# Transformer layer: cross-attention, self-attention, GELU MLP and block-quantised feed-forward

A Trainium2 kernel in raw Bass, and a series of changes to it. Each change is traced through the code, then its result is given.

Five phases run one after another and pass their results through DRAM tensors such as `q_all`, `attT`, `y2`, `x2` and `wq_ff`. In each phase every engine has its own instruction stream, and the streams are ordered only by counting semaphores that start at `START` and rise by fixed amounts per item, tile or piece. In `split_matmul` TensorE multiplies operands split into a high and a low part and sums the three products listed in `CUTS`; ScalarE writes most of the high parts and evaluates the table functions, while VectorE and GpSimd write low parts, reductions and sums. In `cross_phase` the projections and row maxima of item i + 1 are computed while item i is scored, exponentiated and weighted. In `ffn_phase` a tile passes through software-pipelined steps, and the down projection accumulates eleven column blocks of `hT` into `bank[7]`.

## The inputs

The reference program's inputs, by name, type and shape:

~~~text
x: float32 [16, 128, 512]
ctx_1024: float32 [16, 2048, 512]
L0_xattn_wq: float32 [512, 512]
L0_xattn_bq: float32 [512]
L0_xattn_wk: float32 [512, 512]
L0_xattn_bk: float32 [512]
L0_xattn_wv: float32 [512, 512]
L0_xattn_bv: float32 [512]
L0_xattn_wo: float32 [512, 512]
L0_xattn_bo: float32 [512]
L0_attn_ln1_scale: float32 [512]
L0_attn_ln1_bias: float32 [512]
L0_attn_wq: float32 [512, 16, 32]
L0_attn_wk: float32 [512, 16, 32]
L0_attn_wv: float32 [512, 16, 32]
L0_attn_wo: float32 [16, 32, 512]
L0_attn_ln2_scale: float32 [512]
L0_attn_ln2_bias: float32 [512]
L0_attn_w1: float32 [512, 2048]
L0_attn_b1: float32 [2048]
L0_attn_w2: float32 [2048, 512]
L0_attn_b2: float32 [512]
L0_ffn_w_gate: float32 [1408, 512]
L0_ffn_w_up: float32 [1408, 512]
L0_ffn_w_down: float32 [512, 1408]
~~~

## The kernel

This version passes the check below. Parts that the changes do not touch are left out, as marked.

~~~python
import numpy as np
import concourse.bass as bass
from concourse import mybir
from contextlib import ExitStack
F32 = mybir.dt.float32
F32R = mybir.dt.float32r
ACT = mybir.ActivationFunctionType
ALU = mybir.AluOpType
AX = mybir.AxisListType
P = 128
B, S, D = 16, 128, 512
KEYS = 2048
NH, DH = 16, 32
DC = D // P
HG = P // DH
KC = 512
NKC = KEYS // KC
KT = KEYS // P
TPC = KC // P
MT = 4
START = 1
CUTS = ((0, 0), (0, 1), (1, 0))
class Scope:
    def __init__(self, nc, stack, tag):
        self.nc, self.stack, self.tag, self.sems = nc, stack, tag, []
        stack.callback(lambda: nc.clear_and_free_semaphores(self.sems))
    def sb(self, name, shape, dtype=F32):
        return self.stack.enter_context(self.nc.sbuf_tensor(f"{self.tag}_{name}", shape, dtype))
    def ps(self, name, shape):
        return self.stack.enter_context(self.nc.psum_tensor(f"{self.tag}_{name}", shape, F32))
    def sem(self, name):
        self.sems.append(self.nc.alloc_semaphore(f"{self.tag}_{name}"))
        return self.sems[-1]
    def block(self):
        with self.nc.Block() as first:
            @first.gpsimd
            def _(pool):
                for sem in self.sems:
                    pool.sem_inc(sem, START)
        return self.stack.enter_context(self.nc.Block())
def looped(nc, eng, start, end):
    return nc.Fori(start, end, engines=[eng.engine], hint_back_edge=True)
def split_matmul(pe, out, lhs, rhs, first=True, last=True):
    for n, (a, b) in enumerate(CUTS):
        mm = pe.matmul(out, lhs[a], rhs[b], start=first and n == 0, stop=last and n == 2)
    return mm
NORM_LINKS = 6
# ... lines 48 to 59 left out
def q_phase(nc, x, wq, bq, ident, q_all):
    scale = float(DH) ** -0.5
    with ExitStack() as stack:
# ... lines 63 to 86 left out
        NM = B // MT
# ... lines 88 to 90 left out
            def load_x(m):
                for j in range(MT):
                    sp.dma_start(x_t[:, j], x_v[m][:, j]).then_inc(x_loaded[j], 16)
            def store_q(m):
                for g in range(DC):
                    sp.wait_ge(q_ready, START + m * DC + (g + 1))
                    sp.dma_start(q_v[m][g], q_out[:, g % 2]).then_inc(stored[g % 2], 16)
# ... lines 98 to 109 left out
        def _(pool):
            pool.memset(half[:], -0.5).then_inc(half_set, 1)
            pool.wait_ge(half_set, START + 1)
            with looped(nc, pool, 0, NM) as m:
                pool.wait_ge(var_ready, START + m * MT + MT)
                pool.tensor_tensor(rstd[:], st[:, :, 9], half[:], ALU.pow).then_inc(rstd_ready, 1)
# ... lines 116 to 136 left out
        def _(dve):
            def stats(m):
                dve.wait_ge(rstd_ready, START + m)
                for j in range(MT):
                    dve.wait_ge(x_loaded[j], START + m * 16 + 16)
                    norm_stats(dve, x_t[:, j], st[:, j], 1e-5, chain, START + m * MT * NORM_LINKS + j * NORM_LINKS,
                               var_ready)
            def normalise(m):
                dve.wait_ge(rstd_ready, START + m + 1)
                dve.wait_ge(turned, START + m * MT)
                for j in range(MT):
                    dve.tensor_scalar(y_t[:, j], x_t[:, j], st[:, j, 8:9], rstd[:, j:j + 1],
                                      ALU.subtract, ALU.mult).then_inc(y_ready, 1)
            def macro(m, last=False):
                for j in range(MT):
                    dve.wait_ge(yT_hi, START + m * MT + (j + 1))
                    hi = yT[0][:, :, j * S:(j + 1) * S]
                    dve.tensor_tensor(yT[1][:, :, j * S:(j + 1) * S], tr[:, j].rearrange("p (c s) -> p c s", c=DC),
                                      hi.bitcast(F32), ALU.subtract).then_inc(yT_ready, 1)
                if not last:
                    stats(m + 1)
                    normalise(m + 1)
# ... lines 159 to 184 left out
def await_count(eng, sem, value):
    if not isinstance(value, int) or value > 0:
        eng.wait_ge(sem, START + value)
def cross_phase(nc, ctx, wk, bk, wv, bv, ident, q_all, attT):
    NS = NKC * DC
    ADDS = NS - DC
# ... lines 191 to 197 left out
    with ExitStack() as stack:
# ... lines 199 to 239 left out
        def rows(j):
            return slice(j * DH, (j + 1) * DH)
        def cols(n, m):
            return slice(n * m, (n + 1) * m)
        def add_up(eng, i, s):
            eng.wait_ge(exped, START + i * NS + (s + 1))
            eng.wait_ge(summed, START + i * NS + s)
            eng.tensor_tensor(pairs[:], probsT[:, s % 2, :, 0:2], probsT[:, s % 2, :, 2:4], ALU.add).then_inc(paired, 1)
            eng.wait_ge(paired, START + i * NS + (s + 1))
            if s < DC:
                eng.wait_ge(den_done, START + i)
                eng.tensor_tensor(total[:, s], pairs[:, :, 0], pairs[:, :, 1], ALU.add).then_inc(summed, 1)
            else:
                eng.wait_ge(added, START + i * ADDS + (s - DC))
                eng.tensor_tensor(part[:], pairs[:, :, 0], pairs[:, :, 1], ALU.add).then_inc(summed, 1)
                eng.wait_ge(summed, START + i * NS + (s + 1))
                eng.tensor_tensor(total[:, s % DC], total[:, s % DC], part[:], ALU.add).then_inc(added, 1)
        block = sc.block()
        @block.sync
        def _(sp):
            def load_ctx(n, c):
                await_count(sp, ctx_ready, n * NKC + c)
                sp.dma_start(ctx_raw[:], ctx[n][c]).then_inc(ctx_loaded, 16)
            def load_q_max(n):
                await_count(sp, m_done, n * NS)
                sp.dma_start(q_max[:], q_all[n].rearrange("g p s -> p g s")).then_inc(q_max_loaded, 16)
            def load_q(i):
                await_count(sp, scored, i * NS)
                sp.dma_start(q_t[:], q_all[i].rearrange("g p s -> p g s")).then_inc(q_loaded, 16)
            def store(i):
                sp.wait_ge(out_ready, START + (i + 1))
                sp.dma_start(attT[i], out_t[:]).then_inc(stored, 16)
            def macro(i, ahead=True):
                load_ctx(i + 1, 1)
                load_q_max(i + 1)
                load_ctx(i + 1, 2)
                load_ctx(i + 1, 3)
                if ahead:
                    load_ctx(i + 2, 0)
                load_q(i + 1)
                store(i)
            sp.dma_start(probsT[:, 0].rearrange("p j t s -> p (j t s)"), wk.rearrange("p c n -> p (c n)")).then_inc(loaded, 16)
            load_ctx(0, 0)
            load_q_max(0)
# ... lines 284 to 287 left out
            with looped(nc, sp, 0, B - 2) as i:
                macro(i)
            macro(B - 2, ahead=False)
            store(B - 1)
            sp.wait_ge(stored, START + 16 * B)
        @block.gpsimd
        def _(pool):
            def split_ctx(n, c):
                pool.wait_ge(ctx_loaded, START + (n * NKC + c + 1) * 16)
                await_count(pool, v_done, n * KT + (c - 1) * TPC)
                pool.tensor_tensor(ctx_t[0][:, c % 2], ctx_raw[:], one[:].to_broadcast([P, DC, KC]),
                                   ALU.mult).then_inc(ctx_hi, 1)
                pool.wait_ge(ctx_hi, START + n * NKC + (c + 1))
                pool.tensor_tensor(ctx_t[1][:, c % 2], ctx_raw[:], ctx_t[0][:, c % 2].bitcast(F32),
                                   ALU.subtract).then_inc(ctx_ready, 1)
            def add_bias(i):
                pool.wait_ge(normed, START + (i + 1))
                pool.wait_ge(stored, START + i * 16)
                pool.tensor_tensor(out_t[:].rearrange("p (g s) -> p g s", g=DC),
                                   recip[:].rearrange("p (g s) -> p g s", g=DC),
                                   bv_t[:].rearrange("p (g o) -> p g o", o=1).to_broadcast([P, DC, S]),
                                   ALU.add).then_inc(out_ready, 1)
            def macro(i, ahead=True):
                for s in range(NS):
                    add_up(pool, i, s)
                    if s in (1, 5, 9):
                        split_ctx(i + 1, (s + 3) // 4)
                    if ahead and s == 13:
                        split_ctx(i + 2, 0)
                add_bias(i)
            pool.memset(one[:], 1.0).then_inc(set_up, 1)
            pool.memset(ones[:], 1.0).then_inc(set_up, 1)
            pool.memset(shift_in[:], 0.0).then_inc(set_up, 1)
            pool.wait_ge(set_up, START + 3)
            for c in range(NKC):
                split_ctx(0, c)
            split_ctx(1, 0)
            pool.wait_ge(loaded, START + 16 * 5)
            with looped(nc, pool, 0, B - 2) as i:
                macro(i)
            macro(B - 2, ahead=False)
            add_bias(B - 1)
        @block.scalar
        def _(act):
            def item(n, kind, c, t):
                if kind == "k":
                    act.wait_ge(k_done, START + n * NS + (c * DC + t + 1))
                    act.activation(k_t[:, t, cols(c, KC)], proj[:, t % 2], ACT.Identity,
                                   bias=bk_t[:, t:t + 1]).then_inc(k_ready, 1)
                else:
                    act.wait_ge(v_done, START + n * KT + (c * TPC + t + 1))
                    act.activation(v_t[:, c * TPC + t, :], proj[:, t % 2], ACT.Copy).then_inc(v_ready, 1)
            def exp(i, s):
                act.wait_ge(scored, START + i * NS + (s + 1))
                act.wait_ge(pv_done, START + i * NS + max(s - 1, 0))
                act.wait_ge(paired, START + i * NS + max(s - 1, 0))
                act.activation(probsT[:, s % 2].rearrange("p j t s -> p (j t s)"),
                               scores[:].rearrange("p j n -> p (j n)"), ACT.Exp).then_inc(exped, 1)
            def copy_shift(n):
                act.wait_ge(turned, START + (n + 1))
                act.activation(shift[:], scores[:, 0, 0:S], ACT.Copy).then_inc(shift_ready, 1)
            def macro(i, own=True):
                copy_shift(i)
                item(i, "v", NKC - 1, TPC - 1)
                for s in range(NS):
                    exp(i, s)
                    if own:
                        for it in items(s):
                            item(i + 1, *it)
                if own:
                    for v in range(TPC - 1):
                        item(i + 1, "v", NKC - 1, v)
            act.dma_start(total[:].rearrange("p g j s -> p (g j s)"), wv.rearrange("p c n -> p (c n)")).then_inc(loaded, 16)
            act.dma_start(bk_t[:], bk).then_inc(loaded, 16)
            act.dma_start(bv_t[:], bv).then_inc(loaded, 16)
            act.dma_start(id_t[:], ident).then_inc(loaded, 16)
            act.wait_ge(loaded, START + 16 * 5)
            for raw, w in ((probsT[:, 0].rearrange("p j t s -> p (j t s)"), wk_t), (total[:].rearrange("p g j s -> p (g j s)"), wv_t)):
                act.activation(w[0][:].rearrange("p c n -> p (c n)"), raw, ACT.Copy).then_inc(w_hi, 1)
# ... lines 367 to 376 left out
        def _(dve):
            def maximum(n, m):
                c, g = divmod(m, DC)
                dve.wait_ge(m_done, START + n * NS + (m + 1))
                dve.tensor_reduce(maxima[:, c, cols(g, HG)], scores[:], AX.X, ALU.max).then_inc(maxed, 1)
            def negate(n):
                dve.wait_ge(maxed, START + n * NS + NS)
                dve.tensor_reduce(neg_max[:], maxima[:].rearrange("p c h -> p h c"), AX.X, ALU.max,
                                  negate=True).then_inc(negated, 1)
                dve.wait_ge(negated, START + (n + 1))
                await_count(dve, turned, n)
                by_row = neg_max[:].rearrange("p (g j) -> p j g", g=DC)
                slots = shift_in[:].rearrange("p (j r) -> p j r", r=DH)
                dve.tensor_copy(slots[:, :, 0:2 * DC:2].bitcast(F32R), by_row).then_inc(shift_cols, 1)
                dve.wait_ge(shift_cols, START + 2 * n + 1)
                dve.tensor_tensor(slots[:, :, 1:2 * DC:2], by_row, slots[:, :, 0:2 * DC:2],
                                  ALU.subtract).then_inc(shift_cols, 1)
            def normalise(i):
                dve.wait_ge(den_done, START + (i + 1))
                dve.wait_ge(out_ready, START + i)
                dve.reciprocal(recip[:], den[:].rearrange("p g s -> p (g s)")).then_inc(recip_ready, 1)
                dve.wait_ge(recip_ready, START + (i + 1))
                dve.tensor_tensor(recip[:], acc[:].rearrange("p g s -> p (g s)"), recip[:],
                                  ALU.mult).then_inc(normed, 1)
            def macro(i):
                for m in range(NS):
                    maximum(i + 1, m)
                negate(i + 1)
                normalise(i)
            for k, (raw, w) in enumerate(((probsT[:, 0].rearrange("p j t s -> p (j t s)"), wk_t),
                                          (total[:].rearrange("p g j s -> p (g j s)"), wv_t))):
                dve.wait_ge(w_hi, START + k + 1)
                dve.tensor_tensor(w[1][:].rearrange("p c n -> p (c n)"), raw,
                                  w[0][:].rearrange("p c n -> p (c n)").bitcast(F32), ALU.subtract).then_inc(w_ready, 1)
            for g in range(DC):
                dve.tensor_reduce(pick_col[:, g:g + 1], id_t[:].rearrange("p (j r) -> p j r", r=DH)[:, :, 2 * g:2 * g + 2],
                                  AX.XY, ALU.add).then_inc(picked, 1)
                dve.wait_ge(picked, START + 2 * g + 1)
                dve.tensor_copy(pick[:, g], pick_col[:, g:g + 1].to_broadcast([P, P])).then_inc(picked, 1)
            dve.wait_ge(set_up, START + 3)
            for c in range(NKC):
                for g in range(DC):
                    maximum(0, c * DC + g)
# ... lines 420 to 426 left out
        def _(pe):
            def item(n, kind, c, t):
                if kind == "k":
                    if t == 0:
                        pe.wait_ge(ctx_ready, START + n * NKC + (c + 1))
                    if t >= 2:
                        pe.wait_ge(k_ready, START + n * NS + (c * DC + t - 1))
                    else:
                        await_count(pe, v_ready, n * KT + ((c - 1) * TPC + t + 3))
                    for d in range(DC):
                        mm = split_matmul(pe, proj[:, t % 2], [w[:, d, cols(t, P)] for w in wk_t],
                                          [x[:, c % 2, d] for x in ctx_t], d == 0, d == DC - 1)
                    mm.then_inc(k_done, 1)
                else:
                    if t >= 2:
                        pe.wait_ge(v_ready, START + n * KT + (c * TPC + t - 1))
                    else:
                        pe.wait_ge(k_ready, START + n * NS + (c * DC + t + 3))
                    for d in range(DC):
                        if (c, t, d) == (NKC - 1, TPC - 1, DC - 1):
                            turn(n)
                        mm = split_matmul(pe, proj[:, t % 2], [x[:, c % 2, d, cols(t, P)] for x in ctx_t],
                                          [w[:, d] for w in wv_t], d == 0, d == DC - 1)
                    mm.then_inc(v_done, 1)
            def top(n, m):
                c, g = divmod(m, DC)
                pe.wait_ge(k_ready, START + n * NS + (m + 1))
                if m == 0:
                    pe.wait_ge(q_max_loaded, START + (n + 1) * 16)
                for j in range(HG):
                    mm = pe.matmul(scores[:, j], q_max[rows(j), g], k_t[rows(j), g, cols(c, KC)], start=True, stop=True)
                mm.then_inc(m_done, 1)
# ... lines 459 to 472 left out
            def weigh(i, s):
                c, g = divmod(s, DC)
                pe.wait_ge(exped, START + i * NS + (s + 1))
                if s == 0:
                    pe.wait_ge(normed, START + i)
                if g == 0:
                    pe.wait_ge(v_ready, START + i * KT + (c + 1) * TPC)
                for t in range(TPC):
                    for j in range(HG):
# ... lines 482 to 484 left out
            def denominators(i):
                pe.wait_ge(added, START + (i + 1) * ADDS)
                pe.wait_ge(recip_ready, START + i)
                for j in range(HG):
                    mm = pe.matmul(den[rows(j)], ones[:], total[:, :, j], start=True, stop=True)
                mm.then_inc(den_done, 1)
            def turn(n):
                pe.wait_ge(shift_cols, START + 2 * n + 2)
                pe.transpose(scores[:, 0, 0:P], shift_in[:], id_t[:]).then_inc(turned, 1)
            def macro(i, own=True):
                item(i, "v", NKC - 1, TPC - 1)
                for s in range(NS):
                    if own and s > DC:
                        pe.wait_ge(maxed, START + (i + 1) * NS + (s - DC))
                    elif s:
                        pe.wait_ge(exped, START + i * NS + s)
                    score(i, s)
                    if s:
                        weigh(i, s - 1)
                    todo = items(s) if own else []
                    for it in todo[:1]:
                        item(i + 1, *it)
                    if own and s >= DC:
                        pe.wait_ge(exped, START + i * NS + (s + 1))
                        top(i + 1, s - DC)
                    for it in todo[1:]:
                        item(i + 1, *it)
                weigh(i, NS - 1)
                if own:
                    for v in range(TPC):
                        m = NS - DC + v
                        pe.wait_ge(maxed, START + (i + 1) * NS + m)
                        top(i + 1, m)
                        if v < TPC - 1:
                            item(i + 1, "v", NKC - 1, v)
                denominators(i)
            pe.wait_ge(w_ready, START + 2)
            pe.wait_ge(picked, START + 2 * DC)
            pe.wait_ge(set_up, START + 3)
            for c in range(NKC):
                for g in range(DC):
                    item(0, "k", c, g)
                for v in range(TPC):
                    if c < NKC - 1 or v < TPC - 1:
                        item(0, "v", c, v)
                    await_count(pe, maxed, c * DC + v)
                    top(0, c * DC + v)
            with looped(nc, pe, 0, B - 1) as i:
                macro(i)
            macro(B - 1, own=False)
PRODUCT_ORDER = (2, 3, 0, 1)
UNROLL = 4
class Tile:
    def __init__(self, n, k):
        self.n, self.k = n, k
    def back(self, d):
        return Tile(self.n + (self.k - d) // UNROLL, (self.k - d) % UNROLL)
    def count(self, per=1, plus=0):
        return self.n * (UNROLL * per) + (self.k * per + plus)
    def ring(self, n):
        return self.k % n
    def exists(self):
        return not isinstance(self.n, int) or 0 <= self.n < B // UNROLL
# ... lines 548 to 555 left out
def self_phase(nc, att, x, wo, bo, ln1, w_qkv, wo2, ln2, ident, resid, y2):
    eps_k = 0.001
    with ExitStack() as stack:
# ... lines 559 to 611 left out
        def weights_behind(s):
            if isinstance(s.n, int) and s.n == 0 and s.k < 2:
                return ((1, 2, 3), (4,))[s.k]
            return ()
# ... lines 616 to 618 left out
            def load_weights(n):
                await_count(sp, w_ready, n - 1)
                sp.dma_start(w_raw[:, n % 2], weights[n]).then_inc(wload[n % 2], 16)
# ... lines 622 to 644 left out
        def _(pool):
# ... lines 646 to 652 left out
            def rsqrt(k, s):
                pool.wait_ge(var[k], START + s.count(plus=1))
                pool.tensor_tensor(rstd[:, k:k + 1], st[:, k, 9:10], half[:], ALU.pow).then_inc(rstd_ready[k], 1)
            def step(s):
                if s.exists():
                    pool.wait_ge(x_loaded[s.ring(2)], START + s.back(s.ring(2)).count(8, 16))
                    await_count(pool, x1_ready, s.count(plus=-1))
                    pool.tensor_tensor(xbo[:, s.ring(2)], x_t[:, s.ring(2)], rows["bo"][:],
                                       ALU.add).then_inc(xbo_ready, 1)
                if s.exists():
                    rsqrt(0, s)
                    pool.wait_ge(u_ready, START + s.count(plus=1))
                    pool.tensor_tensor(xu[:, s.k], x1[:], u[:, s.k], ALU.add).then_inc(xu_ready, 1)
                    rsqrt(1, s)
                    pool.wait_ge(yn_ready, START + s.count(plus=1))
                    pool.tensor_tensor(ys[:], yn[:], rows["s1"][:], ALU.mult).then_inc(ys_ready, 1)
                    pool.wait_ge(ys_ready, START + s.count(plus=1))
                    await_count(pool, t2, s.count(plus=-1))
                    pool.tensor_tensor(y[:, s.ring(2)], ys[:], rows["b1"][:], ALU.add).then_inc(y_ready, 1)
                e = s.back(3)
                if e.exists():
# ... lines 674 to 677 left out
                    await_count(pool, z_stored[e.ring(2)], e.back(e.ring(2)).count(8))
                    pool.tensor_tensor(z_out[:, e.ring(2)], zs[:], rows["b2"][:], ALU.add).then_inc(z_ready, 1)
            pipeline(nc, pool, step, 3)
        @block.scalar
        def _(act):
            def weights_hi(n):
                act.wait_ge(wload[n % 2], START + 16 * (n // 2 + 1))
                act.activation(w_t[n][0][:], w_raw[:, n % 2], ACT.Copy).then_inc(w_hi, 1)
# ... lines 686 to 714 left out
            def stats(k, src, s):
                norm_stats(dve, src, st[:, k], 1e-5 if k == 0 else 1e-6, linked[k], START + s.count(NORM_LINKS),
                           var[k])
            def normalise(k, dst, src, s, done):
                dve.wait_ge(rstd_ready[k], START + s.count(plus=1))
                dve.tensor_scalar(dst, src, st[:, k, 8:9], rstd[:, k:k + 1], ALU.subtract,
                                  ALU.mult).then_inc(done, 1)
            def weights_lo(n):
                dve.wait_ge(w_hi, START + n + 1)
                dve.tensor_tensor(w_t[n][1][:], w_raw[:, n % 2], w_t[n][0][:].bitcast(F32), ALU.subtract)\
                    .then_inc(w_ready, 1)
# ... lines 726 to 797 left out
        def _(pe):
            pe.wait_ge(rows_loaded, START + 96)
            pe.wait_ge(set_up, START + 4)
            def transposes(dst, src, done):
                for c in range(DC):
                    mm = pe.transpose(dst[:, c * P:(c + 1) * P], src[:, c * P:(c + 1) * P], id_t[:])
                mm.then_inc(done, 1)
# ... lines 805 to 820 left out
            def step(s):
# ... lines 822 to 845 left out
                if e.exists():
                    pe.wait_ge(anT_hi, START + e.count(plus=1))
                    pe.wait_ge(anT_lo, START + e.count(plus=1))
                    pe.wait_ge(x1_ready, START + (s.count(plus=1) if s.exists() else B))
                    if not s.exists():
                        await_count(pe, r_ready, e.count())
# ... lines 852 to 878 left out
HID = 2048
FT = HID // P
FF = 1408
BLOCK = 16
WCOLS = 3 * FF * D // P
QW = 384
QPIECES = WCOLS // QW
QPER = QPIECES // (B // MT)
QLINKS = 8
def in_blocks(a):
    return a.rearrange("p (b k) -> p b k", k=BLOCK)
def spread(a, nb):
    return a[:, 0:nb].rearrange("p (b k) -> p b k", k=1).to_broadcast([P, nb, BLOCK])
def block_scales(dve, src, sc4, width, chain, before):
    nb = width // BLOCK
    amax, scl, rec, rec_less = (a[:, 0:nb] for a in sc4)
    dve.tensor_reduce(amax, in_blocks(src), AX.X, ALU.max, apply_absolute_value=True).then_inc(chain, 1)
    dve.wait_ge(chain, before + 1)
    dve.tensor_scalar(scl, amax, 1.0 / 6.0, 1e-12, ALU.mult, ALU.max).then_inc(chain, 1)
    dve.wait_ge(chain, before + 2)
    dve.reciprocal(rec, scl).then_inc(chain, 1)
    dve.wait_ge(chain, before + 3)
    dve.tensor_scalar(rec_less, rec, 1.0 - 2.0 ** -23, None, ALU.mult).then_inc(chain, 1)
def to_grid(dve, z, mag, chain, before, done):
    dve.tensor_scalar(mag.bitcast(mybir.dt.int32), z.bitcast(mybir.dt.int32), 0x7F800000, None,
                      ALU.bitwise_and).then_inc(chain, 1)
    dve.wait_ge(chain, before + 1)
    dve.tensor_scalar(mag, mag, 1.0, None, ALU.max).then_inc(chain, 1)
    dve.wait_ge(chain, before + 2)
    dve.scalar_tensor_tensor(out=z, in0=mag, scalar=1.5 * 2.0 ** 22, in1=z, op0=ALU.mult,
                             op1=ALU.add).then_inc(chain, 1)
    dve.wait_ge(chain, before + 3)
    dve.scalar_tensor_tensor(out=z, in0=mag, scalar=-1.5 * 2.0 ** 22, in1=z, op0=ALU.mult,
                             op1=ALU.add).then_inc(done, 1)
def quantise(dve, dst, src, mag, sc4, width, chain, before, rounded, rounded_before):
    nb = width // BLOCK
# ... lines 915 to 921 left out
def mlp_phase(nc, y2, w1, b1, w2, b2, ident, w_ff, resid, x2, wq_ff):
    with ExitStack() as stack:
# ... lines 924 to 946 left out
        NM = B // MT
        y_v, r_v, x2_v = (a.rearrange("(m j) s d -> m s j d", j=MT) for a in (y2, resid, x2))
        ff_loaded, ff_stored = [[sc.sem(f"ff_{n}{k}") for k in range(2)] for n in ("loaded", "stored")]
        q_chain, rounded, ff_ready = sc.sem("q_chain"), sc.sem("rounded"), sc.sem("ff_ready")
        ff_v, ffq_v = (a.rearrange("p (m q n) -> m q p n", m=NM, q=QPER) for a in (w_ff, wq_ff))
        def weight_halves(f):
            cols = slice(f * P, (f + 1) * P)
            return [(w_raw[:, f % 2, 0].rearrange("p (c n) -> p c n", c=DC), [w[:, :, cols] for w in w1_t]),
                    (w_raw[:, f % 2, 1], [w[:, f] for w in w2_t])]
        block = sc.block()
        @block.sync
        def _(sp):
            def load_weights(f):
                await_count(sp, w_ready, 2 * (f - 1))
                sp.dma_start(w_raw[:, f % 2, 0].rearrange("p (c n) -> p c n", c=DC), w1[f]).then_inc(w_loaded[f % 2], 16)
                sp.dma_start(w_raw[:, f % 2, 1], w2[:, f]).then_inc(w_loaded[f % 2], 16)
            def macro(m, first=False, last=False):
                if not first:
                    sp.wait_ge(out_ready, START + m * MT)
                    sp.dma_start(r_t[:], r_v[m]).then_inc(r_loaded, 16)
                    sp.dma_start(x2_v[m - 1], out_t[:]).then_inc(stored, 16)
                for f in range(FT):
                    if first and f + 2 < FT:
                        load_weights(f + 2)
                    if f < QPER:
                        await_count(sp, ff_ready, m * QPER + max(f - 1, 0))
                        sp.dma_start(ff_src[:, f % 2], ff_v[m][f]).then_inc(ff_loaded[f % 2], 16)
                    if f == 1 and not last:
                        sp.wait_ge(turned, START + m * MT + MT)
                        sp.dma_start(y_t[:], y_v[m + 1]).then_inc(y_loaded, 16)
                    if 1 <= f <= QPER:
                        sp.wait_ge(ff_ready, START + m * QPER + f)
                        sp.dma_start(ffq_v[m][f - 1], ff_dst[:, (f - 1) % 2]).then_inc(ff_stored[(f - 1) % 2], 16)
            sp.dma_start(id_t[:], ident).then_inc(loaded, 16)
            load_weights(0)
            sp.dma_start(y_t[:], y_v[0]).then_inc(y_loaded, 16)
            sp.dma_start(b1_t[:], b1).then_inc(loaded, 16)
            load_weights(1)
            sp.dma_start(b2_t[:], b2.to_broadcast([P, D])).then_inc(loaded, 16)
            sp.dma_start(r_t[:], r_v[0]).then_inc(r_loaded, 16)
            macro(0, first=True)
            with looped(nc, sp, 1, NM - 1) as m:
                macro(m)
            macro(NM - 1, last=True)
            sp.wait_ge(out_ready, START + NM * MT)
            sp.dma_start(x2_v[NM - 1], out_t[:]).then_inc(stored, 16)
            sp.wait_ge(stored, START + 16 * NM)
            for k in range(2):
                sp.wait_ge(ff_stored[k], START + 16 * NM * ((QPER + 1 - k) // 2))
        @block.gpsimd
        def _(pool):
            for f in range(FT):
                for n, (raw, w) in enumerate(weight_halves(f)):
                    pool.wait_ge(w_hi, START + 2 * f + n + 1)
                    pool.tensor_tensor(w[1], raw, w[0].bitcast(F32), ALU.subtract).then_inc(w_ready, 1)
            pool.wait_ge(loaded, START + 48)
            with looped(nc, pool, 0, NM) as m:
                pool.wait_ge(r_loaded, START + m * 16 + 16)
                for j in range(MT):
                    pool.tensor_tensor(r_t[:, j], r_t[:, j], b2_t[:], ALU.add).then_inc(rb_ready, 1)
        @block.scalar
        def _(act):
            def split_weights(f):
                act.wait_ge(w_loaded[f % 2], START + 32 * (f // 2 + 1))
                for raw, w in weight_halves(f):
                    act.activation(w[0], raw, ACT.Copy).then_inc(w_hi, 1)
            def input_hi(m, j):
                act.wait_ge(turned, START + m * MT + (j + 1))
                act.activation(yT[0][:, :, j * S:(j + 1) * S], tr[:, j % 2].rearrange("p (c s) -> p c s", c=DC),
                               ACT.Copy).then_inc(yT_hi, 1)
            def macro(m, first=False, last=False):
                for f in range(FT):
                    if first and 1 <= f < FT - 1:
                        split_weights(f + 1)
                    act.wait_ge(hid_done, START + m * FT + (f + 1))
                    act.wait_ge(h_lo, START + m * FT + max(f - 1, 0))
                    act.activation(hf[:, f % 2], hid[:, f % 2], ACT.Gelu_apprx_tanh,
                                   bias=b1_t[:, f:f + 1]).then_inc(gelu_done, 1)
                    act.wait_ge(gelu_done, START + m * FT + (f + 1))
                    act.activation(hT[0][:, f % 2], hf[:, f % 2], ACT.Copy).then_inc(h_hi, 1)
                if not last:
                    for j in range(MT):
                        input_hi(m + 1, j)
# ... lines 1030 to 1039 left out
        def _(dve):
            def input_lo(m, j):
                dve.wait_ge(yT_hi, START + m * MT + (j + 1))
                dve.tensor_tensor(yT[1][:, :, j * S:(j + 1) * S], tr[:, j % 2].rearrange("p (c s) -> p c s", c=DC),
                                  yT[0][:, :, j * S:(j + 1) * S].bitcast(F32), ALU.subtract).then_inc(yT_lo, 1)
            def macro(m, last=False):
                for f in range(FT):
                    dve.wait_ge(h_hi, START + m * FT + (f + 1))
                    dve.tensor_tensor(hT[1][:, f % 2], hf[:, f % 2], hT[0][:, f % 2].bitcast(F32),
                                      ALU.subtract).then_inc(h_lo, 1)
                    if f < QPER:
                        q = m * QPER + f
                        dve.wait_ge(ff_loaded[f % 2], START + m * 16 * ((QPER + 1 - f % 2) // 2) + 16 * (f // 2 + 1))
                        dve.wait_ge(ff_stored[f % 2], START + m * 16 * ((QPER + 1 - f % 2) // 2) + 16 * (f // 2))
                        quantise(dve, ff_dst[:, f % 2], ff_src[:, f % 2], ff_mag[:], sc4, QW, q_chain,
                                 START + q * QLINKS, rounded, START + q).then_inc(ff_ready, 1)
                if not last:
                    for j in range(MT):
                        input_lo(m + 1, j)
                dve.wait_ge(rb_ready, START + m * MT + MT)
                dve.wait_ge(stored, START + m * 16)
                for j in range(MT):
                    dve.wait_ge(acc_done, START + m * MT + (j + 1))
                    dve.tensor_tensor(out_t[:, j], acc[:, j], r_t[:, j], ALU.add).then_inc(out_ready, 1)
            for j in range(MT):
                input_lo(0, j)
# ... lines 1066 to 1070 left out
        def _(pe):
            pe.wait_ge(loaded, START + 48)
            def turn(m, j):
                pe.wait_ge(y_loaded, START + m * 16 + 16)
                pe.wait_ge(yT_lo, START + m * MT + max(j - 1, 0))
                for c in range(DC):
                    mm = pe.transpose(tr[:, j % 2, c * P:(c + 1) * P], y_t[:, j, c * P:(c + 1) * P], id_t[:])
                mm.then_inc(turned, 1)
            def macro(m, first=False, last=False):
                def hidden(f):
                    if first:
                        pe.wait_ge(w_ready, START + 2 * f + 2)
                    pe.wait_ge(gelu_done, START + m * FT + max(f - 1, 0))
                    for c in range(DC):
                        mm = split_matmul(pe, hid[:, f % 2], [w[:, c, f * P:(f + 1) * P] for w in w1_t],
                                          [a[:, c] for a in yT], c == 0, c == DC - 1)
                    mm.then_inc(hid_done, 1)
                def output(f):
                    pe.wait_ge(h_lo, START + m * FT + (f + 1))
                    if f == 0:
                        pe.wait_ge(out_ready, START + m * MT)
                    for j in range(MT):
                        mm = split_matmul(pe, acc[:, j], [a[:, f % 2, j * S:(j + 1) * S] for a in hT],
                                          [w[:, f] for w in w2_t], f == 0, f == FT - 1)
                        if f == FT - 1:
                            mm.then_inc(acc_done, 1)
                pe.wait_ge(yT_lo, START + m * MT + MT)
                hidden(0)
                for f in range(1, FT):
                    hidden(f)
                    if f == FT - 1 and not last:
                        turn(m + 1, 0)
                        turn(m + 1, 1)
                    output(f - 1)
                if not last:
                    turn(m + 1, 2)
                    turn(m + 1, 3)
                output(FT - 1)
# ... lines 1109 to 1114 left out
FC = FF // P
CHUNKS = ((0, 512), (512, 512), (1024, 384))
def ffn_phase(nc, x2, wq_ff, ident, out):
    with ExitStack() as stack:
# ... lines 1119 to 1151 left out
        def pieces_before(t):
            return sum(piece[0] < t for piece in pieces)
        def loads_until(t):
            return 16 * sum(load[0] <= t and load[0] % 4 == t % 4 for load in loads)
# ... lines 1156 to 1169 left out
        def h_scales(g):
            c, m = CHUNKS[g]
            return [a[:, c // BLOCK:(c + m) // BLOCK] for a in h_sc4]
# ... lines 1173 to 1194 left out
            def scaled(dst, src, scale, done):
                nb = scale.shape[-1]
                pool.tensor_tensor(in_blocks(dst), in_blocks(src), spread(scale, nb), ALU.mult).then_inc(done, 1)
            def scale_back(e, g):
                cols = slice(CHUNKS[g][0], sum(CHUNKS[g]))
                pool.wait_ge(h_rounded, START + e.count(3, g + 1))
                scaled(hq[:, e.ring(2), cols], hq[:, e.ring(2), cols], h_scales(g)[1], hq_ready)
# ... lines 1202 to 1224 left out
        def _(act):
# ... lines 1226 to 1229 left out
            def step(s):
                e1, e2 = s.back(1), s.back(2)
                for g in range(3):
# ... lines 1233 to 1238 left out
                    if e2.exists():
                        c, m = CHUNKS[g]
                        b = (3 * e2.k + g) % 2
                        act.wait_ge(th, START + e2.count(3, g + 1))
                        act.activation(hT[0][:, c:c + m], bank[4 + b][:, 0:m], ACT.Copy).then_inc(hT_hi, 1)
                if s.exists():
# ... lines 1245 to 1248 left out
        def _(dve):
# ... lines 1250 to 1254 left out
            def round_hidden(e, g):
                cols = slice(CHUNKS[g][0], sum(CHUNKS[g]))
                dve.wait_ge(zh, START + e.count(3, g + 1))
                to_grid(dve, hq[:, e.ring(2), cols], h[:, cols], h_grid, START + e.count(9, 3 * g), h_rounded)
            def step(s):
# ... lines 1260 to 1273 left out
                for g in range(3):
# ... lines 1275 to 1282 left out
                    if e2.exists():
                        b = (3 * e2.k + g) % 2
                        dve.wait_ge(hT_hi, START + e2.count(3, g + 1))
                        dve.tensor_tensor(hT[1][:, cols], bank[4 + b][:, 0:m], hT[0][:, cols].bitcast(F32),
                                          ALU.subtract).then_inc(hT_lo, 1)
                    if e1.exists():
                        dve.wait_ge(h_ready, START + e1.count(3, g + 1))
# ... lines 1290 to 1304 left out
        def _(pe):
# ... lines 1306 to 1314 left out
            def step(s):
                e1, e2 = s.back(1), s.back(2)
                for g in range(3):
# ... lines 1318 to 1329 left out
                    if e2.exists():
                        b = (3 * e2.k + g) % 2
                        pe.wait_ge(hq_ready, START + e2.count(3, g + 1))
                        await_count(pe, hT_lo, e2.count(3, g - 1))
                        for n in range(m // P):
                            mm = pe.transpose(bank[4 + b][:, n * P:(n + 1) * P],
                                              hq[:, e2.ring(2), col + n * P:col + (n + 1) * P], id_t[:])
                        mm.then_inc(th, 1)
                if s.exists():
                    pe.wait_ge(xq_ready, START + s.count(plus=1))
                    await_count(pe, xT_lo, s.count())
                    for c in range(DC):
                        mm = pe.transpose(bank[6][:, c * P:(c + 1) * P], xq[:, s.ring(2), c * P:(c + 1) * P], id_t[:])
                    mm.then_inc(tx, 1)
                if e2.exists():
                    pe.wait_ge(hT_lo, START + e2.count(3, 3))
                    await_count(pe, out_ready, e2.count())
                    for c in range(FC):
                        mm = split_matmul(pe, bank[7][:], [a[:, c * P:(c + 1) * P] for a in hT],
                                          [a[:, c] for a in dT], c == 0, c == FC - 1)
                    mm.then_inc(down, 1)
            pipeline(nc, pe, step, 2)
def build_program(nc, a, out):
    q_all = nc.dram_tensor("q_all", [B, DC, P, S], F32, kind="Internal").ap()
    attT = nc.dram_tensor("attT", [B, P, DC * S], F32, kind="Internal").ap()
    resid, y2, x2 = (nc.dram_tensor(n, [B, S, D], F32, kind="Internal").ap() for n in ("resid", "y2", "x2"))
    wq_ff = nc.dram_tensor("wq_ff", [P, WCOLS], F32, kind="Internal").ap()
    q_phase(nc, a["x"], a["xwq"], a["xbq"], a["ident"], q_all)
    cross_phase(nc, a["ctx"], a["xwk"], a["xbk"], a["xwv"], a["xbv"], a["ident"], q_all, attT)
    self_phase(nc, attT, a["x"], a["xwo"], a["xbo"], (a["ln1_scale"], a["ln1_bias"]), (a["wq"], a["wk"], a["wv"]),
               a["wo"], (a["ln2_scale"], a["ln2_bias"]), a["ident"], resid, y2)
    mlp_phase(nc, y2, a["w1"], a["b1"], a["w2"], a["b2"], a["ident"], a["w_ff"], resid,
              x2, wq_ff)
    ffn_phase(nc, x2, wq_ff, a["ident"], out)
def kernel(x, ctx_1024, L0_xattn_wq, L0_xattn_bq, L0_xattn_wk, L0_xattn_bk, L0_xattn_wv, L0_xattn_bv, L0_xattn_wo,
# ... lines 1365 to 1369 left out
    def tiled(w, rows=None):
        w = np.asarray(w)
        w = w.reshape(w.shape[0] if rows is None else rows, -1)
        return w.reshape(w.shape[0] // P, P, -1).transpose(1, 0, 2)
    def column(b):
        return np.asarray(b).reshape(-1, P).T
    def row(b):
        return np.asarray(b).reshape(1, -1)
# ... lines 1378 to 1393 left out
    for name, array in arrays.items():
        array = np.ascontiguousarray(array)
        in_map[f"in_{name}"] = array
        aps[name] = nc.dram_tensor(f"in_{name}", array.shape, mybir.dt.from_np(array.dtype),
                                   kind="ExternalInput").ap()
    out = nc.dram_tensor("out", (B, S, D), F32, kind="ExternalOutput").ap()
# ... lines 1400 to 1403 left out
~~~

## The check

Each version is built for the chip and then run in the instruction-level simulator with its race detector on. The run must end, and the outputs must be finite and agree with the reference within bounds. A version can fail by a data race (a PSUM bank conflict among them), a semaphore race, a deadlock, NaN or inf, wrong values, a read of memory that it has not written, or a refusal by the build. The simulator fills memory that was never written with NaN and refuses most reads of bytes that still belong to an earlier tile.

## Change 1, to the kernel above

~~~diff
--- before.py
+++ after.py
@@ -300,6 +300,19 @@
                 pool.wait_ge(ctx_hi, START + n * NKC + (c + 1))
                 pool.tensor_tensor(ctx_t[1][:, c % 2], ctx_raw[:], ctx_t[0][:, c % 2].bitcast(F32),
                                    ALU.subtract).then_inc(ctx_ready, 1)
+            def add_up(i, s):
+                pool.wait_ge(exped, START + i * NS + (s + 1))
+                pool.wait_ge(summed, START + i * NS + s)
+                pool.tensor_tensor(pairs[:], probsT[:, s % 2, :, 0:2], probsT[:, s % 2, :, 2:4], ALU.add).then_inc(paired, 1)
+                pool.wait_ge(paired, START + i * NS + (s + 1))
+                if s < DC:
+                    pool.wait_ge(den_done, START + i)
+                    pool.tensor_tensor(total[:, s], pairs[:, :, 0], pairs[:, :, 1], ALU.add).then_inc(summed, 1)
+                else:
+                    pool.wait_ge(added, START + i * ADDS + (s - DC))
+                    pool.tensor_tensor(part[:], pairs[:, :, 0], pairs[:, :, 1], ALU.add).then_inc(summed, 1)
+                    pool.wait_ge(summed, START + i * NS + (s + 1))
+                    pool.tensor_tensor(total[:, s % DC], total[:, s % DC], part[:], ALU.add).then_inc(added, 1)
             def add_bias(i):
                 pool.wait_ge(normed, START + (i + 1))
                 pool.wait_ge(stored, START + i * 16)
@@ -307,10 +320,10 @@
                                    recip[:].rearrange("p (g s) -> p g s", g=DC),
                                    bv_t[:].rearrange("p (g o) -> p g o", o=1).to_broadcast([P, DC, S]),
                                    ALU.add).then_inc(out_ready, 1)
-            def macro(i, ahead=True):
+            def macro(i, own=True, ahead=True):
                 for s in range(NS):
-                    add_up(pool, i, s)
-                    if s in (1, 5, 9):
+                    add_up(i, s)
+                    if own and s in (1, 5, 9):
                         split_ctx(i + 1, (s + 3) // 4)
                     if ahead and s == 13:
                         split_ctx(i + 2, 0)
@@ -1342,9 +1355,10 @@
                         mm = pe.transpose(bank[6][:, c * P:(c + 1) * P], xq[:, s.ring(2), c * P:(c + 1) * P], id_t[:])
                     mm.then_inc(tx, 1)
                 if e2.exists():
-                    pe.wait_ge(hT_lo, START + e2.count(3, 3))
                     await_count(pe, out_ready, e2.count())
                     for c in range(FC):
+                        if c * P in (CHUNKS[g][0] for g in range(3)):
+                            pe.wait_ge(hT_lo, START + e2.count(3, c * P // 512 + 1))
                         mm = split_matmul(pe, bank[7][:], [a[:, c * P:(c + 1) * P] for a in hT],
                                           [a[:, c] for a in dT], c == 0, c == FC - 1)
                     mm.then_inc(down, 1)
~~~

The change gives GpSimd its own add_up, adds an own argument to its macro, and splits the hT_lo wait before the bank[7] matmuls into one per chunk. Two things are to be checked: whether the local add_up keeps the waits and increments on paired, summed and added that the other engines count on, and whether each hT_lo wait covers the hT columns read after it.

`NS` is 16 and `ADDS` is 12. The local `add_up(i, s)` issues the waits and adds of the shared function, in the same order, with `pool` in the place of `eng`. Per item it raises `paired` 16 times, `summed` 16 times (on `total[:, s]` for s 0 to 3, on `part` for s 4 to 15) and `added` 12 times. `act.wait_ge(paired, START + i * NS + max(s - 1, 0))` advances by 16 per item and `pe.wait_ge(added, START + (i + 1) * ADDS)` by 12, so the counts agree. `own` is True in `macro(i)` and `macro(B - 2, ahead=False)`, so `split_ctx` still runs at s 1, 5 and 9.

`FC` is 11, and the chunks start at columns 0, 512 and 1024, which are c 0, 4 and 8. There `c * P // 512 + 1` gives 1, 2 and 3. VectorE raises `hT_lo` once per chunk, behind `dve.wait_ge(hT_hi, START + e2.count(3, g + 1))`, so each count means that both halves of that chunk exist. Blocks 0–3, 4–7 and 8–10 lie inside chunks 0, 1 and 2, so every block is read behind its chunk's wait.

Verdict: it passes the check.

Result: the version passed the check.

## Change 2, to the kernel above

~~~diff
--- before.py
+++ after.py
@@ -525,10 +525,10 @@
                 for g in range(DC):
                     item(0, "k", c, g)
                 for v in range(TPC):
-                    if c < NKC - 1 or v < TPC - 1:
-                        item(0, "v", c, v)
+                    item(0, "v", c, v)
                     await_count(pe, maxed, c * DC + v)
                     top(0, c * DC + v)
+            turn(0)
             with looped(nc, pe, 0, B - 1) as i:
                 macro(i)
             macro(B - 1, own=False)
~~~

The change issues the last "v" item of item 0 in the tensor engine's prologue and calls turn(0) once more before the loop, leaving macro as it was. Two things are to be checked: whether each turn(0) can have its shift_cols wait met by work issued before it, and whether v_done and turned rise exactly as often as their waiters count.

With `NKC`, `TPC` and `DC` all 4, the prologue's last round has c = 3, v = 3. TensorE has issued `top(0, 0)` to `top(0, 14)`, so `m_done` reaches START + 15 = 16. It then enters `item(0, "v", 3, 3)`, whose d = 3 pass calls `turn(0)` and stops at `pe.wait_ge(shift_cols, START + 2 * n + 2)`, a wait for 3. `top(0, 15)` stands behind it in the same queue.

`negate(0)` raises `shift_cols` only after `dve.wait_ge(maxed, START + n * NS + NS)`, a wait for 17. Fifteen reductions have brought `maxed` to 16. VectorE stands in `maximum(0, 15)` at `dve.wait_ge(m_done, START + n * NS + (m + 1))`, which needs 17. The rise to 17 belongs to `top(0, 15)`, so TensorE waits for VectorE and VectorE for TensorE.

The counts hold a second fault. `macro(0)` still issues `item(0, "v", 3, 3)`, so item 0 would raise `v_done` 17 times against `KT` = 16, and `turned` three times against one. The queue stops in the prologue, before any surplus arises.

Verdict: it deadlocks.

Result: the version deadlocked.

~~~text
DeadlockException: Deadlock detected!
simulate(): machine quiescent with 18 timeline(s) still parked — deadlock:
  Core 0: DVE waits for PE, PE waits for DVE.
  The program has branches, so an instruction said to be still to come may never run.
  Core 0: DVE is stuck at I-1520 (TensorReduce, kernel.py:381): x_m_done (Sem114) is 16 and must be >= 17. PE I-2268 (Matmult, kernel
~~~

## Change 3, to the kernel above

~~~diff
--- before.py
+++ after.py
@@ -960,6 +960,9 @@
                 await_count(sp, w_ready, 2 * (f - 1))
                 sp.dma_start(w_raw[:, f % 2, 0].rearrange("p (c n) -> p c n", c=DC), w1[f]).then_inc(w_loaded[f % 2], 16)
                 sp.dma_start(w_raw[:, f % 2, 1], w2[:, f]).then_inc(w_loaded[f % 2], 16)
+            def load_ff(m, f):
+                await_count(sp, ff_ready, m * QPER + max(f - 1, 0))
+                sp.dma_start(ff_src[:, f % 2], ff_v[m][f]).then_inc(ff_loaded[f % 2], 16)
             def macro(m, first=False, last=False):
                 if not first:
                     sp.wait_ge(out_ready, START + m * MT)
@@ -968,15 +971,17 @@
                 for f in range(FT):
                     if first and f + 2 < FT:
                         load_weights(f + 2)
-                    if f < QPER:
-                        await_count(sp, ff_ready, m * QPER + max(f - 1, 0))
-                        sp.dma_start(ff_src[:, f % 2], ff_v[m][f]).then_inc(ff_loaded[f % 2], 16)
+                    if 2 <= f < QPER:
+                        load_ff(m, f)
                     if f == 1 and not last:
                         sp.wait_ge(turned, START + m * MT + MT)
                         sp.dma_start(y_t[:], y_v[m + 1]).then_inc(y_loaded, 16)
                     if 1 <= f <= QPER:
                         sp.wait_ge(ff_ready, START + m * QPER + f)
                         sp.dma_start(ffq_v[m][f - 1], ff_dst[:, (f - 1) % 2]).then_inc(ff_stored[(f - 1) % 2], 16)
+                if not last:
+                    load_ff(m + 1, 0)
+                    load_ff(m + 1, 1)
             sp.dma_start(id_t[:], ident).then_inc(loaded, 16)
             load_weights(0)
             sp.dma_start(y_t[:], y_v[0]).then_inc(y_loaded, 16)
@@ -984,6 +989,8 @@
             load_weights(1)
             sp.dma_start(b2_t[:], b2.to_broadcast([P, D])).then_inc(loaded, 16)
             sp.dma_start(r_t[:], r_v[0]).then_inc(r_loaded, 16)
+            load_ff(0, 0)
+            load_ff(0, 1)
             macro(0, first=True)
             with looped(nc, sp, 1, NM - 1) as m:
                 macro(m)
@@ -1342,9 +1349,10 @@
                         mm = pe.transpose(bank[6][:, c * P:(c + 1) * P], xq[:, s.ring(2), c * P:(c + 1) * P], id_t[:])
                     mm.then_inc(tx, 1)
                 if e2.exists():
-                    pe.wait_ge(hT_lo, START + e2.count(3, 3))
                     await_count(pe, out_ready, e2.count())
                     for c in range(FC):
+                        if c * P in (CHUNKS[g][0] for g in range(3)):
+                            pe.wait_ge(hT_lo, START + e2.count(3, c * P // 512 + 1))
                         mm = split_matmul(pe, bank[7][:], [a[:, c * P:(c + 1) * P] for a in hT],
                                           [a[:, c] for a in dT], c == 0, c == FC - 1)
                     mm.then_inc(down, 1)
~~~

The change moves the loads of each macro's first two ff_src pieces ahead of that macro through load_ff, and splits the hT_lo wait before the bank[7] matmuls by chunk. Two things are to be checked: whether load_ff overwrites an ff_src slot only after quantise has read its previous piece, and whether each hT_lo wait covers the hT columns that the following matmuls read.

`QPER` is 11, so a macro has pieces 0 to 10, and slot `f % 2` is last used by piece 10 (slot 0) or 9 (slot 1). `load_ff(m + 1, 0)` and `load_ff(m + 1, 1)` both wait for `ff_ready` at START + (m + 1) * 11, when all 11 pieces of macro m have been quantised. The store at f = 11 already awaited `START + m * QPER + f`, the same value, so nothing new can block. Inside the macro, f from 2 to 10 waits for f - 1 pieces, which includes piece f - 2 of its slot. Each macro's pieces load slot 0 six times and slot 1 five times, matching the `(QPER + 1 - f % 2) // 2` in VectorE's `ff_loaded` wait.

In the down projection, `c * P` equals a chunk start at c = 0, 4 and 8, where the awaited counts are `e2.count(3, 1)`, `e2.count(3, 2)` and `e2.count(3, 3)`. One `hT_lo` increment follows each chunk's `hT[1]` write, itself behind `hT_hi`. Blocks 0–3, 4–7 and 8–10 read columns 0–511, 512–1023 and 1024–1407, exactly the awaited chunks.

Verdict: it passes the check.

Result: the version passed the check.

## Change 4, to the kernel above

~~~diff
--- before.py
+++ after.py
@@ -1342,9 +1342,10 @@
                         mm = pe.transpose(bank[6][:, c * P:(c + 1) * P], xq[:, s.ring(2), c * P:(c + 1) * P], id_t[:])
                     mm.then_inc(tx, 1)
                 if e2.exists():
-                    pe.wait_ge(hT_lo, START + e2.count(3, 3))
                     await_count(pe, out_ready, e2.count())
                     for c in range(FC):
+                        if c * P in (CHUNKS[g][0] for g in range(3)):
+                            pe.wait_ge(hT_lo, START + e2.count(3, c * P // 512 + 1))
                         mm = split_matmul(pe, bank[7][:], [a[:, c * P:(c + 1) * P] for a in hT],
                                           [a[:, c] for a in dT], c == 0, c == FC - 1)
                     mm.then_inc(down, 1)
~~~

The change replaces the single hT_lo wait before the bank[7] matmuls with a wait at the first column block of each chunk. Two things are to be checked: whether each hT_lo count guarantees that both halves of hT are written for the blocks read before the next wait, and whether hT is rewritten for the next tile only after these matmuls have read it.

ScalarE writes `hT[0][:, c:c + m]` and raises `hT_hi` once per chunk. VectorE waits for `START + e2.count(3, g + 1)` of it, writes that chunk of `hT[1]` and raises `hT_lo`. The matmuls wait at c = 0, 4 and 8 for counts 1, 2 and 3 of the tile. Blocks 0–3 end at column 512, blocks 4–7 at 1024 and blocks 8–10 at 1408, the ends of the three chunks. Both halves are therefore written before any block reads them. `out_ready` is still awaited ahead of c = 0, the first write to `bank[7]`.

ScalarE rewrites `hT[0]` for the next tile behind `act.wait_ge(th, START + e2.count(3, g + 1))`, and `th` rises on that tile's transposes. TensorE issues those in its next step, behind the `bank[7]` matmuls. The Trainium skill, "TensorE: Matmul & The Clock Gate", states that matmuls complete in program order and that a transpose is one. The rise of `th` thus follows the last read of `hT`, and VectorE's rewrite of `hT[1]` follows `hT_hi`.

Verdict: it passes the check.

Result: the version passed the check.
